# A change to a kernel

A Trainium2 kernel in raw Bass. Each change is traced through the code before it is run; then its result is given, and at the end why.

## The inputs

The reference program's inputs, by name, type and shape:

~~~text
x: float32 [4, 512, 256]
ctx_1024: float32 [4, 512, 256]
fside_BxSxS2_0: float32 [4, 512, 512]
mask_BxSxS2_ik1: int32 [4, 512, 512]
L0_attn_a_param: float32 [256]
L0_attn_w_in: float32 [8, 32, 32]
L0_attn_w_a: float32 [8, 32, 32]
L0_xattn_in_proj_w: float32 [768, 256]
L0_xattn_in_proj_b: float32 [768]
L0_xattn_out_w: float32 [256, 256]
L0_xattn_out_b: float32 [256]
L0_ffn_W_fc: float32 [1024, 256]
L0_ffn_b_fc: float32 [1024]
L0_ffn_A_fc: float32 [16, 256]
L0_ffn_B_fc: float32 [1024, 16]
L0_ffn_W_proj: float32 [256, 1024]
L0_ffn_b_proj: float32 [256]
L0_ffn_A_proj: float32 [16, 1024]
L0_ffn_B_proj: float32 [256, 16]
L1_attn_in_proj_weight: float32 [768, 256]
L1_attn_in_proj_bias: float32 [768]
L1_attn_out_proj_weight: float32 [256, 256]
L1_attn_out_proj_bias: float32 [256]
L1_xattn_wq_k: float32 [256, 256]
L1_xattn_wq_b: float32 [256]
L1_xattn_wk_k: float32 [256, 256]
L1_xattn_wk_b: float32 [256]
L1_xattn_wv_k: float32 [256, 256]
L1_xattn_wv_b: float32 [256]
L1_xattn_wo_k: float32 [256, 256]
L1_xattn_wo_b: float32 [256]
L1_ffn_g1: float32 [256]
L1_ffn_Wq: float32 [256, 256]
L1_ffn_Wdkv: float32 [256, 128]
L1_ffn_Wuk: float32 [128, 256]
L1_ffn_Wuv: float32 [128, 256]
L1_ffn_Wo: float32 [256, 256]
L1_ffn_g2: float32 [256]
L1_ffn_gate_w: float32 [256, 8]
L1_ffn_w1: float32 [8, 256, 512]
L1_ffn_w2: float32 [8, 512, 256]
~~~

## The kernel

This version passes the check below. Parts that the changes do not touch are left out, as marked.

~~~python
import concourse.bass as bass
from concourse import mybir
from contextlib import ExitStack
F32 = mybir.dt.float32
BF16 = mybir.dt.bfloat16
F16 = mybir.dt.float16
I32 = mybir.dt.int32
U32 = mybir.dt.uint32
ALU = mybir.AluOpType
ACT = mybir.ActivationFunctionType
AX = mybir.AxisListType
P = 128
NB, S, D = 4, 512, 256
H, HD = 16, 16
NT = S // P
NC = D // P
G, J = 4, 4
F = 1024
NF = F // P
R = 16
LAT = 128
NE, EH = 8, 512
# ... lines 23 to 34 left out
ROWS = len(Q_PARTS) * HD
Q_SLOPE = ROWS
K_SLOPE = ROWS + 3
ALL_ROWS = ROWS + 9
CLAMPED = {h: (0 if h < 7 else 1 if h < 9 else 2, 2 if h % 2 == 0 else 1) for h in range(11)}
# ... lines 40 to 42 left out
for _h, (_d, _n) in CLAMPED.items():
# ... lines 44 to 46 left out
PACK = [
# ... lines 48 to 54 left out
PACK_AT, _at = {}, 0
for _name, _n in PACK:
    PACK_AT[_name] = (_at, _n)
    _at += _n
PACK_COLS = _at
FFN_AT = PACK_AT["fc"][0]
GATES_END = PACK_AT["l0_qb"][0]
# ... lines 62 to 65 left out
BATCHES = ((0, 1), (2, 3))
TILES = [(2 * S * len(batch) - NE) // P + NE for batch in BATCHES]
# ... lines 68 to 83 stand in the diff
S_BANKS = (0, 1)
T_BANKS = (2, 3, 4)
V_BANK = 5
# ... lines 87 to 89 left out
GROUPED = 2
MAXIMA = 4
# ... lines 92 to 102 left out
    return max(i for i in range(G) if piece_of(u, i) == g)
def corrections(h, q):
# ... lines 105 to 111 stand in the diff
def norm_buffer(n):
    return {0: 0, 2: 0, 5: 0}.get(n, 1)
FIRST_LOADS = {"gates": 1.2, "x0": 2.4, "half": 0.1, "lora": 0.9, "pack": 6.2, "wa": 3.6, "ct": 2.4, "const": 0.6, "x1": 2.4, "k_rows": 0.9,
               "one_rows": 0.3, "ffn": 9.4, "wo": 1.2, "x2": 2.4, "x3": 2.4}
# ... lines 116 to 121 stand in the diff
    first = [("IN", name) for name in FIRST_LOADS]
    loads += [("WS", 0)]
    for u in range(UNITS):
# ... lines 125 to 147 left out
        else:
# ... lines 149 to 151 left out
            if b == BATCHES[batch_of(b)][-1]:
                k = batch_of(b)
                n = TILES[k]
# ... lines 155 to 160 stand in the diff
                    down = [("ED", k, i - 1)]
# ... lines 162 to 169 stand in the diff
            loads += [("CL", u)]
        if b == NB - 1 and a < CAUSAL:
            loads += [("WL", a + 1), ("WS", a + 1)]
# ... lines 173 to 179 left out
        for g in range(G):
            score += [("S", u, g, s, n) for s in range(quads(u)) for n in range(J)] + [("P", u, g)]
            turned += [("M", u, g)]
            for s in range(quads(u)):
                keys += [("T", u, g, s, n) for n in range(J)]
                if a == MASKED:
                    grouped += [("E", u, g, s, 0), ("E", u, g, s, 1)]
                values += [("V", u, g, s)]
            values += [("C", u, g)]
# ... lines 189 to 195 stand in the diff
              "QK": "DVE", "VP": "DVE", "OU": "DVE", "DN": "DVE", "RO": "DVE", "EU": "DVE"}
# ... lines 197 to 200 left out
def late(st):
# ... lines 202 to 207 stand in the diff
        at -= TILES[k]
        k += 1
    return (kind, k, at)
def parts_of(st, rings):
    kind, rest = st[0], st[1:]
    side = []
    ring, banks = (rings["late"], LATE_BANKS) if late(st) else (rings["side"], SIDE_BANKS)
# ... lines 215 to 233 left out
    if kind in ("WL", "WO"):
# ... lines 235 to 265 left out
    if kind == "LS":
        b, n = rest
        src = {0: (("ZT", b), "ACT"), 1: (("OU", b, 1), "DVE"), 2: (("DN", b, 1, 3), "DVE"), 3: (("OU", NB + b, 1), "DVE"),
               4: (("OU", 2 * NB + b, 1), "DVE")}[n]
        return [("DVE", 2.5, [src]), ("POOL", 1.9, [])]
    if kind == "RS":
        b, n = rest
        src = (("LZ", b, 4), "ACT") if n == 5 else (("OU", 3 * NB + b, 1), "DVE")
# ... lines 274 to 284 left out
        src = {(0, 1): ("LZ", b, 0), (1, 0): ("LZ", b, 1), (1, 1): ("LZ", b, 2), (2, 1): ("LZ", b, 3), (3, 1): ("RZ", b, 5)}[a, f]
# ... lines 286 to 315 left out
        room = [(("OP", u - 1, piece_of(u - 1, g), o), "SP") for g in (2 * c, 2 * c + 1)] if u else []
# ... lines 317 to 324 left out
        room = [(("V", u - 2, G - 1, quads(u - 2) - 1), "PE")] if u > 1 else []
# ... lines 326 to 336 left out
        room = {0: [(("DN", NB - 1, 1, 3), "PE")], 1: [(("T", 2 * NB - 1, G - 1, NT - 1, J - 1), "PE")]}
# ... lines 338 to 346 left out
        ring = rings["s"]
        room = [(ring[-len(S_BANKS)], "DVE")] if len(ring) >= len(S_BANKS) else []
# ... lines 349 to 365 left out
        ring = rings["t"]
        room = [(ring[-len(T_BANKS)], "ACT")] if len(ring) >= len(T_BANKS) else []
# ... lines 368 to 370 left out
    if kind == "T":
        u, g, s, n = rest
        a = kind_of(u)
        ring = rings["t"]
        room = [(ring[-len(T_BANKS)], "ACT")] if len(ring) >= len(T_BANKS) else []
# ... lines 376 to 446 left out
    if kind == "SX":
        b, t = rest
        return [("POOL", 2.54, [(("RB", batch_of(b)), "DVE")], 1.3)]
# ... lines 450 to 464 stand in the diff
        if kind == "EU":
            return [("PE", 2 * mm, side + last + [(("EW", k, i, 0), "SP"), (("EH", k, i), "ACT")]),
                    ("ACT", 0.65, [(tile_steps("ED", at - 2), "PE")] if at > 1 else []), ("DVE", 0.72, [])]
# ... lines 468 to 488 stand in the diff
    if kind == "SO":
        b, f = rest
        return [("SP", 0.5, [(("FZ", b, f), "DVE")], 0.45 * len(FINAL[b][f]))]
# ... lines 492 to 498 stand in the diff
       1): 0.2, ("C", 1): 7.9, ("C", 2): -14.3, ("C", 3): -5.2, "R": -0.5, ("R", 0): 0.5, ("R", 2): -1.0, ("R", 3):
       -0.4, "N": -2.6, ("N", 0): 1.4, ("N", 2): 1.2, ("N", 3): 0.2, "WS": -2.8, "CL": 4.8, ("CL", 0): -1.2, "WL":
       -27.1, "ZF": -3.8, ("CL", 2): -24.1, "WO": -5.9, "AL": 6.4, "ML": 4.4, "MN": 1.2, "EW": -7.2, ("EW", 0): 3.2,
# ... lines 502 to 511 left out
    if st[0] in ATTENTION:
        return LAG.get(st[0], 0.0) + LAG.get((st[0], kind_of(st[1])), 0.0)
    if st[0] in EXPERTS:
# ... lines 515 to 520 left out
    ready, free, order, pe_runs = {}, dict.fromkeys(("PE", "DVE", "ACT", "POOL", "SP", "DMA"), 0.0), [], []
# ... lines 522 to 536 left out
        st = strands[i][heads[i]]
        heads[i] += 1
        at = 0.0
# ... lines 540 to 553 left out
        if st[0] in ("M", "T"):
# ... lines 555 to 560 left out
FILL_MM, FILL_SHARE, FILL_FROM, FILL_UPTO, FILL_WINDOW, FILL_BUSY = 0.056, 0.6, 0.4, 40, 3.4, 0.75
def next_of_rings(order):
    rings, items = {"s": [], "t": [], "side": [], "late": [], "v": []}, []
    for i, st in enumerate(order):
        if st[0] == "S":
            rings["s"].append((i, st))
        elif st[0] in ("M", "T"):
# ... lines 568 to 573 left out
def fill(order, ready, pe_runs):
    rings, at = next_of_rings(order), dict.fromkeys(("s", "t", "side", "late", "v"), 0)
    ends = {"s": len(S_BANKS), "t": len(T_BANKS), "side": len(SIDE_BANKS), "late": len(LATE_BANKS), "v": 1}
    lp = [i for i, st in enumerate(order) if st[0] == "GT"][0]
    busy, out, done = [], [], 0
    for i, before, begin, end in pe_runs:
        out += order[done:i]
        done = i
# ... lines 582 to 585 left out
        share = sum(max(0.0, min(e, begin) - max(b, begin - FILL_WINDOW)) for b, e in busy[-60:]) / FILL_WINDOW
# ... lines 587 to 609 left out
COUNT, _n = {}, {}
for _st in ORDER:
    _k = FAMILY.get(_st[0], _st[0])
    _n[_k] = _n.get(_k, 0) + 1
    COUNT[_st] = _n[_k]
# ... lines 615 to 625 left out
def nth(*st):
    return COUNT[st]
def norm_before(st):
    mine = [x for x in NORMS[:NORMS.index(st)] if norm_buffer(x[2]) == norm_buffer(st[2])]
# ... lines 630 to 632 left out
        self.count = 0
    def one(self):
        self.count += 1
        return 1
def decoder(nc, ins, out):
    ctx = ExitStack()
    with ctx:
        def sb(name, shape, dt=F32):
            return ctx.enter_context(nc.sbuf_tensor(name, shape, dt))
        def sem(name):
            return ctx.enter_context(nc.semaphore(name))
        pack = sb("pack", [P, FFN_AT])
# ... lines 645 to 647 left out
        y2 = sb("y2", [P, NT, D])
# ... lines 649 to 653 left out
        ones = sb("ones", [P, 32])
        prob = sb("prob", [P, PROBS, J, S])
        rest = sb("rest", [P, 2, NC, S])
# ... lines 657 to 661 left out
        sums = [sb(f"sums{i}", [P, J * S // P]) for i in range(2)]
# ... lines 663 to 669 stand in the diff
        mrow = [sb(f"mrow{i}", [3 * J, S], BF16) for i in range(2)]
# ... lines 671 to 681 left out
        chosen = sb("chosen", [P, NB, NT, NE], BF16)
# ... lines 683 to 688 stand in the diff
            return va[u % 2][:, t, (HD + 1) * h:(HD + 1) * h + 32]
        def bank(b):
            return ps[:, b * BANK:(b + 1) * BANK]
        def side_bank(*st, i=0):
            if late(st):
                return bank(LATE_BANKS[LATE_AT[st] % len(LATE_BANKS)])
            return bank(SIDE_BANKS[(SIDE_AT[st] + i) % len(SIDE_BANKS)])
# ... lines 696 to 706 left out
        stp = room_b[:, 3072:4096].rearrange("p (c s) -> p c s", c=NC)
# ... lines 708 to 716 stand in the diff
            neg = at[:, 0:1024].bitcast(BF16).rearrange("p (a s) -> p a s", a=NT)
# ... lines 718 to 720 left out
        w1 = [slot[:, 0:NC * EH].rearrange("p (c n) -> p c n", c=NC) for slot in slots]
        w2 = [slot[:, NC * EH:].rearrange("p (m n) -> p m n", m=NH) for slot in slots]
# ... lines 723 to 739 stand in the diff
        def weight(n):
# ... lines 741 to 767 left out
        s_consts = sem("routing_constants_loaded")
        s_zf = sem("places_zeroed")
# ... lines 770 to 781 stand in the diff
        s_exp1 = sem("softplus_logarithm")
        s_prep = sem("decay_scale_ready")
        s_v = sem("vector_steps")
# ... lines 785 to 803 left out
        s_norm = sem("normalised")
        s_lnorm = sem("layer_normalised")
        s_squares = sem("squares_summed")
        s_tr = sem("turned")
        s_xt = sem("feature_major_ready")
        s_xb = sem("bias_added")
# ... lines 810 to 822 left out
        s_va = sem("values_ready")
# ... lines 824 to 831 left out
        s_e = sem("weighed")
        s_pv = sem("values_summed")
# ... lines 834 to 845 left out
        s_zero = sem("zeros_ready")
# ... lines 847 to 855 left out
        s_edc = sem("expert_down_copied")
        s_ea = sem("expert_added")
# ... lines 858 to 867 left out
        def _(sp):
# ... lines 869 to 883 left out
            for st in ORDER:
# ... lines 885 to 901 left out
                elif kind == "OP":
# ... lines 903 to 908 left out
                    rows = slice(J * HD * (g % 2), J * HD * (last % 2 + 1))
# ... lines 910 to 914 left out
                elif kind == "ML":
# ... lines 916 to 926 left out
                    dst, src = masks(b)[2], ("mask", "mask_t", "group")[i]
# ... lines 928 to 943 left out
                elif kind == "R":
# ... lines 945 to 947 left out
                    before = 2 * u + g // 2 - 1
                    if before >= 0:
                        sp.wait_ge(s_o, nth("N", before // 2, before % 2))
                    sp.dma_start(rs[64 * i:64 * i + 64:HD, :], sums[i][:, :]).then_inc(s_rows[i], 16)
# ... lines 952 to 965 stand in the diff
                    slot = at % WEIGHT_SLOTS
# ... lines 967 to 969 left out
                    else:
                        sp.wait_ge(s_max, nth("S", 3 * NB - 1, G - 1, NT - 1, J - 1))
                        sp.wait_ge(s_pv, nth("V", 3 * NB - 1, G - 1, NT - 1))
# ... lines 973 to 975 left out
                    else:
                        sp.dma_start(w2[slot], ins["w2"][bass.ds(e, 1)].rearrange("o p m n -> (o p) m n")).then_inc(s_e2[slot], 16)
                elif kind == "EA":
                    e = st[1]
                    sp.wait_ge(s_t, nth("T", UNITS - 1, G - 1, NT - 1, J - 1))
                    sp.wait_ge(s_s, nth("S", UNITS - 1, G - 1, NT - 1, J - 1))
                    sp.dma_start(of_expert[:, e * NH * D:(e + 1) * NH * D], ins["w2"][e].rearrange("p m n -> p (m n)")).then_inc(s_kept, 16)
                elif kind == "EX":
                    k, i = st[1:]
                    at = tile_at(k, i)
# ... lines 986 to 997 stand in the diff
                    sp.wait_ge(s_norm, nth("FZ", b, f))
                    sp.dma_start(out[b][:, ts, :], x[b][:, ts, :]).then_inc(s_out, 16)
            sp.wait_ge(s_out, 16 * sum(len(parts_) for parts_ in FINAL))
        @block.tensor
        def _(pe):
# ... lines 1003 to 1012 left out
            for st in ORDER:
                kind = st[0]
                if kind == "WU":
# ... lines 1016 to 1023 left out
                    elif r == "v":
                        dst, before = bank(V_BANK), G * new[1] + new[2] - 1
# ... lines 1026 to 1300 left out
        def _(act):
# ... lines 1302 to 1309 left out
            for st in ORDER:
# ... lines 1311 to 1424 left out
                elif kind == "C":
                    u, g = st[1:]
                    i_ = g % 2
                    before = 2 * u + g // 2
# ... lines 1429 to 1444 left out
                elif kind == "EH":
# ... lines 1446 to 1452 left out
                    act.activation(hx[at % 2].rearrange("p c s -> p (c s)"), side_bank(*st)[:, 0:D], ACT.Copy).then_inc(s_hx, 1)
                elif kind == "EU":
# ... lines 1455 to 1458 left out
                    act.activation(eh[at % 2].rearrange("p m s -> p (m s)"), side_bank(*st), ACT.Tanh, scale=0.5).then_inc(s_th, 1)
                elif kind == "ED":
                    at = tile_at(*st[1:])
# ... lines 1462 to 1468 stand in the diff
                pool.memset(va[i][:, :, :].rearrange("p t n -> p (t n)"), 1.0).then_inc(s_set, 1)
            pool.memset(ones[:, 0:HD], 0.0).then_inc(s_set, 1)
            pool.memset(ones[:, HD:32], 1.0).then_inc(s_set, 1)
# ... lines 1472 to 1475 left out
            for st in ORDER:
# ... lines 1477 to 1486 left out
                elif kind in ("LS", "RS"):
                    i_ = norm_buffer(st[2])
                    pool.wait_ge(s_var, COUNT[st])
                    if kind == "RS":
                        pool.tensor_tensor(rstd[:, i_, :], ve[:, i_, :], half[:, :], ALU.pow).then_inc(s_rstd, 1)
                    else:
                        pool.tensor_tensor(rstd[:, i_, :], ve[:, i_, :], half[:, :], ALU.pow).then_inc(s_g, mine.one())
                        pool.wait_ge(s_g, mine.count)
                        pool.tensor_tensor(shift[:, i_, :], mv[:, i_, :, 0], rstd[:, i_, :], ALU.mult).then_inc(s_g, mine.one())
                        pool.wait_ge(s_g, mine.count)
# ... lines 1497 to 1503 stand in the diff
                    pool.wait_ge(s_zf, 16 * len(BATCHES))
# ... lines 1505 to 1532 stand in the diff
                    name = O_BIAS[kind_of(u)] if f else "proj_b"
                    pool.wait_ge(s_tr, nth("TR", u, f, 1))
                    pool.wait_ge(s_tr, nth("TR", u, f, 0))
                    pool.tensor_tensor(x[b][:, :, :], x[b][:, :, :], w(name).rearrange("p (a n) -> p a n", a=1).to_broadcast([P, NT, D]),
                                       ALU.add).then_inc(s_xb, 1)
        @block.vector
        def _(dve):
# ... lines 1540 to 1561 left out
            scale, inv = small[:, 20:22], small[:, 22:24]
            for st in ORDER:
# ... lines 1564 to 1573 left out
                elif kind == "QZ":
                    n, k = st[1:]
                    cut = slice(k * 1024, (k + 1) * 1024)
                    wt, q_, add = w(("fc", "proj")[n])[:, cut], qtmp[k], product[n][:, cut]
# ... lines 1578 to 1680 left out
                elif kind == "VP":
# ... lines 1682 to 1686 left out
                    src = side_bank(*st).rearrange("p (t h d) -> p t h d", t=2, h=H)
# ... lines 1688 to 1694 left out
                elif kind == "S":
                    u, g, s, n = st[1:]
                    a, src, slot = kind_of(u), score_bank(*st), (G * u + g) % MAXIMA
# ... lines 1698 to 1708 left out
                elif kind == "P":
# ... lines 1710 to 1713 left out
                    if G * u + g >= MAXIMA:
                        before = G * u + g - MAXIMA
# ... lines 1716 to 1723 left out
                elif kind == "E":
# ... lines 1725 to 1732 left out
                    two = slice(2 * h, 2 * h + 2)
# ... lines 1734 to 1740 left out
                elif kind == "N":
# ... lines 1742 to 1747 left out
                    dve.tensor_tensor(otc[:, c, :], otc[:, c, :], rinv[:, :], ALU.mult).then_inc(s_o, 1)
                elif kind == "OU":
                    u, v = st[1:]
                    a, b, src = kind_of(u), seq_of(u), side_bank(*st)
                    dst = x[b][:, 2 * v:2 * v + 2, :].rearrange("p t n -> p (t n)")
                    dve.wait_ge(s_ou, COUNT[st])
# ... lines 1754 to 1760 stand in the diff
                        dve.tensor_tensor(dst, src, dst, ALU.add).then_inc(s_res, 1)
                elif kind == "RO":
                    dve.wait_ge(s_ro, COUNT[st])
                    dve.tensor_copy(logit[:, 0, :], side_bank(*st)[:, 0:NT * NE]).then_inc(s_lg, 1)
# ... lines 1765 to 1774 left out
                elif kind == "RK":
# ... lines 1776 to 1780 left out
                    for t in range(NT):
                        other = l3[:, t:t + 1, :].to_broadcast([P, NE, NE])
                        own = l3[:, t, :].rearrange("p (e a) -> p e a", a=1).to_broadcast([P, NE, NE])
# ... lines 1784 to 1789 left out
                        dve.tensor_tensor(r1, r1, w("before"), ALU.mult).then_inc(s_v, mine.one())
# ... lines 1791 to 1806 left out
                elif kind == "RB":
                    k = st[1]
                    bs = BATCHES[k]
                    nt, b0 = NT * len(bs), bs[0]
# ... lines 1811 to 1813 left out
                    many, first, ends = rank[:, 0, 96:96 + NE], rank[:, 0, 96 + NE:96 + 2 * NE], rank[:, 1, 96:96 + NE]
# ... lines 1815 to 1818 left out
                    src = side_bank(*st)
# ... lines 1820 to 1830 left out
                    dve.tensor_tensor_scan(ends, route("one"), many, 0.0, ALU.mult, ALU.add).then_inc(s_v, mine.one())
# ... lines 1832 to 1847 left out
                    for j, which in enumerate((top, low)):
                        dve.tensor_scalar(place[:, j, b0:bs[-1] + 1, :].rearrange("p b t -> p (b t)"), which, -1.0, None, ALU.add).then_inc(s_v, mine.one())
                        dve.tensor_tensor(eq.rearrange(te, e=NE), by_place.rearrange(te, e=NE),
                                          which.rearrange("p (t a) -> p t a", a=1).to_broadcast([P, nt, NE]), ALU.is_equal).then_inc(s_v, mine.one())
                        dve.wait_ge(s_v, mine.count)
                        dve.tensor_tensor(eq, eq, cb, ALU.mult).then_inc(s_v, mine.one())
                        dve.wait_ge(s_v, mine.count)
# ... lines 1855 to 1860 stand in the diff
                                      route("numbers")[:, 0:ng * PACKED].rearrange("p (i a) -> p i a", a=1).to_broadcast([P, ng * PACKED, NE]),
                                      ends.rearrange("p (a e) -> p a e", a=1).to_broadcast([P, ng * PACKED, NE]), ALU.is_ge).then_inc(s_v, mine.one())
                    dve.wait_ge(s_v, mine.count)
                    tile_of, scaled = rank[:, 1, 0:ng * PACKED], rank[:, 0, 0:ng * PACKED]
                    dve.tensor_reduce(tile_of, wide.rearrange("p (i e) -> p i e", e=NE), AX.X, ALU.add).then_inc(s_v, mine.one())
                    dve.wait_ge(s_v, mine.count)
                    dve.tensor_scalar(of_tile[:, tile_at(k, 0):tile_at(k, nk)], tile_of[:, 0:nk], NE - 1.0, None, ALU.min).then_inc(s_v, mine.one())
# ... lines 1868 to 1871 left out
                    dve.tensor_reduce(tile_of[:, 0:ng], scaled.rearrange("p (a i) -> p a i", i=PACKED), AX.X, ALU.add).then_inc(s_v, mine.one())
                    dve.wait_ge(s_v, mine.count)
                    dve.tensor_copy(packed[:, k, 0:ng], tile_of[:, 0:ng]).then_inc(s_route, 1)
                elif kind == "EU":
                    at = tile_at(*st[1:])
# ... lines 1877 to 1902 stand in the diff
                    for t in tiles:
                        dve.bn_aggr(mv[:, 2, t, :], stats[:, 2, t, :]).then_inc(s_v, mine.one())
                    dve.wait_ge(s_v, mine.count)
                    dve.tensor_scalar(ve[:, 2, ts], mv[:, 2, ts, 1], LN_EPS, None, ALU.add).then_inc(s_var, 1)
# ... lines 1907 to 1917 left out
def lay_out(np, i):
    def rows(m):
# ... lines 1920 to 1930 left out
    w0, b0 = i["L0_xattn_in_proj_w"], i["L0_xattn_in_proj_b"]
# ... lines 1932 to 1957 left out
    pack = np.concatenate([p[name].reshape(P, n) for name, n in PACK], 1)
    def tiles(a):
# ... lines 1960 to 1965 left out
        "mask": tiles(i["mask_BxSxS2_ik1"]), "mask_t": tiles(i["mask_BxSxS2_ik1"].transpose(0, 2, 1)),
# ... lines 1967 to 1969 left out
def constants(np):
    bf16 = mybir.dt.np(BF16)
    def in_parts(v, count=3, dtype=bf16):
# ... lines 1973 to 1980 left out
    one = np.ones((3, H, S), bf16)
# ... lines 1982 to 1991 left out
    const = np.concatenate([const, clamp_ident.view(bf16)], 1)
# ... lines 1993 to 1998 stand in the diff
        route[f"run{n}"] = np.broadcast_to(np.where(np.arange(NE * nt) % nt, 1.0, 0.0).astype(np.float32), (P, NE * nt))
    return {"route": np.concatenate([route[name] for name in ROUTE], 1), "k_rows": k_rows, "one_rows": one, "q_rows": np.stack(in_parts(line)), "clamp": clamp, "const": const,
            "half": np.full((P, NT), -0.5, np.float32)}
def kernel(**inputs):
# ... lines 2003 to 2007 left out
    ins = {name: nc.dram_tensor(f"in_{name}", a.shape, mybir.dt.from_np(a.dtype), kind="ExternalInput").ap()
# ... lines 2009 to 2014 left out
~~~

## The check

Each version is built for the chip and then run in the instruction-level simulator with its race detector on. The run must end, and the outputs must be finite and agree with the reference within bounds. A version can fail by a data race, a semaphore race, a deadlock, NaN or inf, wrong values, a read of memory that it has not written, or a refusal by the build. The simulator fills memory that was never written with NaN and refuses most reads of bytes that still belong to an earlier tile.

## Change 1, to the kernel above

~~~diff
--- before.py
+++ after.py
@@ -68,16 +68,19 @@
 WEIGHT_SLOTS = 3
 KEPT_FROM = 10
 PACKED = 8
-GATHERS = 4
+MARKS = 4
+WIDE = D + MARKS
+TRASH = 2
+TOGETHER = 2
 ROUTE, _at = {}, 0
-for _name, _n in [("tri", P // 2), ("ones", P // 2), ("numbers", -(-max(TILES) // PACKED) * PACKED), ("powers", PACKED), ("one", NE)] + [
+for _name, _n in [("tri", P // 2), ("ones", P // 2), ("numbers", -(-max(TILES) // PACKED) * PACKED), ("powers", PACKED), ("one", NE), ("rows", NB * NT), ("own", max(TILES))] + [
         (f"run{_n}", NE * NT * _n) for _n in sorted({len(_batch) for _batch in BATCHES})]:
     ROUTE[_name] = (_at, _n)
     _at += _n
 ROUTE_COLS = _at
-XIN_AT = GATES_END + ROUTE_COLS
-GATHER_AT = XIN_AT + 2 * D
-assert GATHER_AT + GATHERS * D <= PACK_AT["m_lat"][0]
+XIN_AT = ROUTE_COLS
+BACK_AT = XIN_AT + 2 * WIDE
+assert BACK_AT + TOGETHER * 2 * D <= PACK_AT["m_lat"][0]
 WINDOW, ALIBI, MASKED, CAUSAL = range(4)
 UNITS = 4 * NB
 QUADS = {WINDOW: 1, ALIBI: NT, MASKED: NT, CAUSAL: NT}
@@ -105,7 +108,7 @@
     first, n = CLAMPED.get(h, (NT, 0))
     return [(d, CLAMP_AT[h] + m * (S - first * P) + (d - first) * P) for d in range(first, q + 1) for m in range(n)]
 FAMILY = {"RS": "LS", "FS": "LS", "FZ": "RZ"}
-FINAL = [[(0, 1, 2, 3)]] * (NB - 1) + [[(0, 1, 2), (3,)]]
+FINAL = [[(0, 1, 2, 3)]] * (NB - 2) + [[(0, 1), (2, 3)]] * 2
 NORM_AFTER = {WINDOW: 1, ALIBI: 3, MASKED: 4}
 def batch_of(b):
     return [k for k, batch in enumerate(BATCHES) if b in batch][0]
@@ -116,6 +119,7 @@
 def streams():
     before, later, ops, score, turned, keys, grouped, values, recips, normal = ([] for _ in range(10))
     context = []
+    marks = []
     mask, loads, outs, routes, rows, experts, weights, sums, quant, ffn, kept, added, normed = ([] for _ in range(13))
     quant += [("LP", n, k) for n in range(2) for k in range(4)] + [("QM",), ("QS",)]
     quant += [("QZ", n, k) for n in range(2) for k in range(2)]
@@ -155,6 +159,7 @@
                 routes += [("RB", k)] + [("SX", c, t) for c in BATCHES[k] for t in range(NT)]
                 weights += [("EW", k, i, j) for i in range(n) for j in range(2) if not j or tile_at(k, i) < KEPT_FROM]
                 rows += [("EX", k, i) for i in range(n)]
+                marks += [("EI", k, i) for i in range(n)]
                 experts += [("EH", k, 0), ("EU", k, 0), ("EH", k, 1)]
                 for i in range(1, n):
                     turn = [("EH", k, i + 1)] if i + 1 < n else []
@@ -162,8 +167,8 @@
                     experts += [("EU", k, i)] + (turn + down if late(("EU", k, i)) else down + turn)
                 experts += [("ED", k, n - 1)]
                 for c in BATCHES[k]:
-                    sums += [("CG", c, t) for t in range(NT)]
-                    added += [("CA", c, t) for t in range(NT)]
+                    sums += [("CG", c, t) for t in range(0, NT, TOGETHER)]
+                    added += [("CA", c, t) for t in range(0, NT, TOGETHER)]
                     for f in range(len(FINAL[c])):
                         normed += [("FS", c, f), ("FZ", c, f), ("SO", c, f)]
         if a in (WINDOW, MASKED) and u:
@@ -189,7 +194,7 @@
             recips += [("R", u, g)]
         normal += [("N", u, 0), ("N", u, 1)]
     kept += [("EA", e) for e in range(NE)]
-    return [first, kept, added, normed, ops, turned, values, recips, normal, loads, outs, mask, weights, rows, context, before, later, routes, sums, grouped,
+    return [first, kept, added, normed, ops, turned, values, recips, normal, loads, outs, mask, weights, rows, marks, context, before, later, routes, sums, grouped,
             keys, score, quant, ffn, experts]
 SIDE_KINDS = ("LP", "GT", "TR", "LT", "QK", "VP", "OU", "UP", "DN", "HT", "RO", "RB", "EH", "EU", "ED")
 FREES_SIDE = {"LP": "ACT", "GT": "ACT", "ZT": "ACT", "TR": "ACT", "LT": "ACT", "UP": "ACT", "HT": "ACT", "EH": "ACT", "ED": "ACT", "RB": "DVE",
@@ -202,6 +207,8 @@
     return st[0] in ("EH", "EU", "ED") and tile_at(*st[1:]) >= KEPT_FROM
 def tile_at(k, i):
     return sum(TILES[:k]) + i
+def nth_back(b, t):
+    return (NT * BATCHES[batch_of(b)].index(b) + t) // TOGETHER
 def tile_steps(kind, at):
     k = 0
     while at >= TILES[k]:
@@ -450,15 +457,17 @@
     if kind == "EA":
         last = (UNITS - 1, G - 1, NT - 1, J - 1)
         return [("SP", 0.8, [(("T",) + last, "PE"), (("S",) + last, "PE")], 1.6)]
-    if kind in ("EW", "EX", "EH", "EU", "ED"):
+    if kind in ("EW", "EX", "EI", "EH", "EU", "ED"):
         k, i = rest[:2]
         at = tile_at(k, i)
         if kind == "EW":
             room = [(tile_steps(("EU", "ED")[rest[2]], at - WEIGHT_SLOTS), "PE")] if at >= WEIGHT_SLOTS else []
             return [("SP", 1.0, [(("RB", k), "DVE"), (("V", 3 * NB - 1, G - 1, NT - 1), "PE")] + room, 1.6)]
         if kind == "EX":
-            room = [(tile_steps("EH", at - 2), "PE")] if at > 1 else []
+            room = [(tile_steps("EH", at - 2), "PE"), (tile_steps("EI", at - 2), "DVE")] if at > 1 else []
             return [("SP", 0.5, [(("SX", BATCHES[k][-1], NT - 1), "POOL")] + room, 0.6)]
+        if kind == "EI":
+            return [("DVE", 0.55, [(("EX", k, i), "SP")] + ([(tile_steps("ED", at - 2), "POOL")] if at > 1 else []))]
         last = [(("S", UNITS - 1, G - 1, NT - 1, J - 1), "DVE"), (("C", UNITS - 1, G - 1), "ACT")] if late(st) else []
         if kind == "EH":
             return [("PE", 0.3, side + last + [(("EX", k, i), "SP")]), ("ACT", 0.4, [(tile_steps("EU", at - 2), "PE")] if at > 1 else [])]
@@ -468,21 +477,21 @@
         down = [(("EW", k, i, 1), "SP")] if at < KEPT_FROM else [(("EA", NE - 1), "SP")]
         more = 0.0 if at < KEPT_FROM else 0.8 if at == KEPT_FROM or i % PACKED == 0 else 0.2
         return [("PE", 2 * mm + more, side + last + down + [(("EU", k, i), "DVE")]),
-                ("ACT", 0.45, [(tile_steps("ED", at - 2), "SP")] if at > 1 else []), ("SP", 0.5, [], 0.6)]
+                ("ACT", 0.45, [(("EI", k, i), "DVE")] + ([(tile_steps("ED", at - 2), "POOL")] if at > 1 else [])), ("POOL", 1.27, [], 0.6)]
     if kind == "CG":
         b, t = rest
         k = batch_of(b)
-        done = [(("ED", k, TILES[k] - 1), "SP"), (("ED", k, TILES[k] - 2), "SP")]
-        i = NT * BATCHES[k].index(b) + t
+        done = [(("ED", k, TILES[k] - 1), "POOL"), (("ED", k, TILES[k] - 2), "POOL")]
+        i = nth_back(b, t)
         done += [(("XB", 3 * NB - 1, 1), "POOL")] if k == 0 and i == 0 else []
-        done += [(("CA", BATCHES[k][(i - 2) // NT], (i - 2) % NT), "DVE")] if k == 0 and i > 1 else []
-        return [("POOL", 2.54, done, 1.3)]
+        done += [(("CA", BATCHES[k][(i - 1) * TOGETHER // NT], (i - 1) * TOGETHER % NT), "DVE")] if k == 0 and i else []
+        return [("SP", 0.5, done, 1.6)]
     if kind == "CA":
-        return [("DVE", 1.0, [(("CG",) + rest, "POOL")])]
+        return [("DVE", 1.4, [(("CG",) + rest, "SP")])]
     if kind == "FS":
         b, f = rest
         n = len(FINAL[b][f])
-        return [("DVE", 0.2 + 0.5 * n, [(("CA", b, FINAL[b][f][-1]), "DVE")]), ("POOL", 1.04, [])]
+        return [("DVE", 0.2 + 0.5 * n, [(("CA", b, FINAL[b][f][-TOGETHER]), "DVE")]), ("POOL", 1.04, [])]
     if kind == "FZ":
         b, f = rest
         return [("DVE", 0.35 * len(FINAL[b][f]), [(("FS", b, f), "POOL")])]
@@ -492,7 +501,7 @@
     raise ValueError(kind)
 HOP = 0.15
 LANDING = 1.9
-EXPERTS = ("EW", "EX", "EH", "EU", "ED", "SX", "CG", "CA")
+EXPERTS = ("EW", "EX", "EI", "EH", "EU", "ED", "SX", "CG", "CA")
 ATTENTION = ("S", "P", "M", "T", "E", "V", "C", "R", "N", "QK", "SL", "VP", "OP", "OU", "TR", "CL")
 LAG = {"IN": -20.0, "EA": -0.7, "CA": -12.3, ("CA", 0): 2.3, ("CA", 1): 13.4, "FZ": 0.1, "SO": 1.0, "OP": -5.1, ("OP",
        0): -26.6, ("OP", 1): 4.2, ("OP", 2): -7.2, ("OP", 3): 4.9, ("M", 3): -0.3, "C": -30.1, ("C", 0): 7.2, ("V",
@@ -663,7 +672,7 @@
         wa = sb("wa", [P, QKVO])
         room_a = sb("room_a", [P, 4096])
         room_b = sb("room_b", [P, 4096])
-        room_h = sb("room_h", [P, 4096])
+        room_h = sb("room_h", [P, NB * NT * WIDE])
         mx = sb("mx", [P, MAXIMA, NT, J])
         mr = sb("mr", [P, NT, J])
         mp = sb("mp", [P, MAXIMA, NT, 3, J], BF16)
@@ -683,6 +692,9 @@
         place = sb("place", [P, 2, NB, NT], U32)
         share = sb("share", [P, 2, NB, NT])
         of_tile = sb("of_tile", [P, sum(TILES)], U32)
+        is_first = sb("is_first", [P, 2])
+        row_share = sb("row_share", [P, 2])
+        row_back = sb("row_back", [P, 2], U32)
         packed = sb("packed", [P, len(BATCHES), -(-max(TILES) // PACKED)], U32)
         ps = ctx.enter_context(nc.psum_tensor("ps", [P, 8 * BANK], F32))
         def values(u, t, h):
@@ -708,9 +720,11 @@
         clamp = room_b[:, 0:CLAMP_COLS // 2].bitcast(F16)
         xg = [x[b][:, :, :].rearrange("p t n -> p (t n)").rearrange("p (c s) -> p c s", c=NC) for b in range(NB)]
         yt = y[:, :, :].rearrange("p t n -> p (t n)").rearrange("p (c s) -> p c s", c=NC)
-        hid = room_h[:, :].rearrange("p (m s) -> p m s", m=NF)
-        weighed = room_h[:, :].rearrange("p (i j s) -> p i j s", i=GROUPED, j=J)
-        h2 = [room_h[:, b * 1024:(b + 1) * 1024].rearrange("p (t n) -> p t n", t=NT) for b in range(NB)]
+        hid = room_h[:, 0:NF * S].rearrange("p (m s) -> p m s", m=NF)
+        weighed = room_h[:, 0:GROUPED * J * S].rearrange("p (i j s) -> p i j s", i=GROUPED, j=J)
+        h2_marks = room_h[:, :].rearrange("p (b t n) -> p b t n", b=NB, t=NT)
+        h2_rows = [h2_marks[:, b, :, :] for b in range(NB)]
+        h2 = [rows[:, :, 0:D] for rows in h2_rows]
         ht = y2[:, :, :].rearrange("p t n -> p (t n)").rearrange("p (c s) -> p c s", c=NC)
         def masks(b):
             at = room_a if b % 2 == 0 else room_b
@@ -723,17 +737,18 @@
         eh = [room_b[:, 2048 + i * EH:2048 + (i + 1) * EH].rearrange("p (m s) -> p m s", m=NH) for i in range(2)]
         hx = [room_b[:, 3072 + i * D:3072 + (i + 1) * D].rearrange("p (c s) -> p c s", c=NC) for i in range(2)]
         outr = [room_b[:, 3584 + i * D:3584 + (i + 1) * D] for i in range(2)]
-        xin = [pack[:, XIN_AT + i * D:XIN_AT + (i + 1) * D] for i in range(2)]
+        xin = [pack[:, XIN_AT + i * WIDE:XIN_AT + (i + 1) * WIDE] for i in range(2)]
         kept_rows = prob[:, :, :, :].rearrange("p i j s -> p (i j s)")
-        late_rows = [kept_rows[:, i * D:(i + 1) * D] for i in range(2 * NT * len(BATCHES[-1]))]
-        gathered = [pack[:, GATHER_AT + i * D:GATHER_AT + (i + 1) * D] for i in range(GATHERS)]
+        back = [pack[:, BACK_AT:BACK_AT + TOGETHER * 2 * D]]
+        back += [kept_rows[:, i * TOGETHER * 2 * D:(i + 1) * TOGETHER * 2 * D] for i in range(NT * len(BATCHES[-1]) // TOGETHER)]
+        back = [rows.rearrange("p (t j n) -> p t j n", t=TOGETHER, j=2) for rows in back]
         rank = ct[:, 1, :].rearrange("p (a n) -> p a n", a=2)
         def route(name):
             at, n = ROUTE[name]
-            return pack[:, GATES_END + at:GATES_END + at + n]
+            return pack[:, at:at + n]
         tri, all_ones = route("tri").bitcast(BF16), route("ones").bitcast(BF16)
-        xs = [nc.dram_tensor(f"sorted_{k}", (n * P, D), F32, kind="Internal").ap() for k, n in enumerate(TILES)]
-        ys = [nc.dram_tensor(f"expert_out_{k}", (n * P, D), F32, kind="Internal").ap() for k, n in enumerate(TILES)]
+        xs = [nc.dram_tensor(f"sorted_{k}", (n * P, WIDE), F32, kind="Internal").ap() for k, n in enumerate(TILES)]
+        ys = nc.dram_tensor("expert_out", (TRASH + 2 * NB * S, D), F32, kind="Internal").ap()
         lora = prob[0:R, :, :, :].rearrange("p i j s -> p (i j s)")[:, 0:2 * (D + F)]
         product = [room_h[:, 2048 * n:2048 * (n + 1)] for n in range(2)]
         qtmp = [z[:, :, :].rearrange("p t n -> p (t n)") for z in (y, y2)]
@@ -770,12 +785,13 @@
         s_sx = [sem(f"batch_{k}_sorted") for k in range(len(BATCHES))]
         s_ex = [sem(f"sorted_tokens_{i}_loaded") for i in range(2)]
         s_eo = [sem(f"expert_out_{i}_stored") for i in range(2)]
-        s_cg = [sem(f"expert_out_{i}_gathered") for i in range(GATHERS)]
+        s_cg = sem("expert_out_back")
         s_md = [sem(f"maximum_{i}_in_operand") for i in range(2)]
         s_spread = [sem(f"sums_{i}_spread") for i in range(2)]
         s_packed = [sem(f"heads_{i}_packed") for i in range(2)]
         s_rows = [sem(f"reciprocals_{i}_in_rows") for i in range(2)]
-        s_late = [sem(f"expert_out_of_last_{i}_gathered") for i in range(NT * len(BATCHES[-1]))]
+        s_late = [sem(f"expert_out_of_last_{i}_back") for i in range(NT * len(BATCHES[-1]) // TOGETHER)]
+        s_ei = sem("rows_and_shares_of_tile_ready")
         s_out = sem("stored")
         s_set = sem("buffers_set")
         s_sp = sem("softplus_begun")
@@ -952,14 +968,15 @@
                 elif kind == "ZF":
                     k = st[1]
                     sp.wait_ge(s_zero, 1)
-                    sp.dma_start(xs[k].rearrange("(i p) n -> p i n", p=P), y2[:, 0:1, :].to_broadcast([P, TILES[k], D])).then_inc(s_zf, 16)
+                    sp.dma_start(xs[k].rearrange("(i p) n -> p i n", p=P),
+                                 y2[:, :, :].rearrange("p t n -> p (t n)")[:, 0:WIDE].rearrange("p (a n) -> p a n", a=1).to_broadcast([P, TILES[k], WIDE])).then_inc(s_zf, 16)
                 elif kind == "RC":
                     sp.wait_ge(s_hid, nth("UP", NB - 1, NF - 1))
                     sp.wait_ge(s_f, nth("QK", 2 * NB - 1, 1, 1))
                     sp.wait_ge(s_va, nth("VP", 2 * NB - 1, 1))
                     sp.wait_ge(s_xb, nth("XB", 2 * NB - 1, 0))
                     sp.wait_ge(s_xb, nth("XB", 2 * NB - 1, 1))
-                    sp.dma_start(pack[:, GATES_END:GATES_END + ROUTE_COLS], ins["route"]).then_inc(s_consts, 16)
+                    sp.dma_start(pack[:, 0:ROUTE_COLS], ins["route"]).then_inc(s_consts, 16)
                 elif kind == "EW":
                     k, i, j = st[1:]
                     at = tile_at(k, i)
@@ -986,12 +1003,24 @@
                     sp.wait_ge(s_sx[k], 16 * 2 * NT * len(BATCHES[k]))
                     if at > 1:
                         sp.wait_ge(s_eh, at - 1)
+                        sp.wait_ge(s_ei, 2 * (at - 1))
                     sp.dma_start(xin[at % 2], xs[k][i * P:(i + 1) * P, :]).then_inc(s_ex[at % 2], 16)
-                elif kind == "ED":
-                    k, i = st[1:]
-                    at = tile_at(k, i)
-                    sp.wait_ge(s_edc, at + 1)
-                    sp.dma_start(ys[k][i * P:(i + 1) * P, :], outr[at % 2]).then_inc(s_eo[at % 2], 16)
+                elif kind == "CG":
+                    b, t = st[1:]
+                    k = batch_of(b)
+                    for i in range(2):
+                        sp.wait_ge(s_eo[i], 16 * ((sum(TILES[:k + 1]) + 1 - i) // 2))
+                    if k == 0 and nth_back(b, t) == 0:
+                        sp.wait_ge(s_va, nth("VP", 3 * NB - 1, 1))
+                        sp.wait_ge(s_xb, nth("XB", 3 * NB - 1, 1))
+                    elif k == 0:
+                        sp.wait_ge(s_ea, COUNT["CA", BATCHES[0][(nth_back(b, t) - 1) * TOGETHER // NT], (nth_back(b, t) - 1) * TOGETHER % NT])
+                    elif nth_back(b, t) == 0:
+                        sp.wait_ge(s_pv, nth("V", UNITS - 1, G - 1, NT - 1))
+                    at = TRASH + 2 * (S * b + P * t)
+                    rows = ys[at:at + 2 * P * TOGETHER, :].rearrange("(t p j) n -> p t (j n)", t=TOGETHER, j=2)
+                    into = back[1 + nth_back(b, t)] if k else back[0]
+                    sp.dma_start(into.rearrange("p t j n -> p t (j n)"), rows).then_inc(s_late[nth_back(b, t)] if k else s_cg, 16)
                 elif kind == "SO":
                     b, f = st[1:]
                     ts = slice(FINAL[b][f][0], FINAL[b][f][-1] + 1)
@@ -1462,7 +1491,8 @@
                     act.wait_ge(s_ed, at + 1)
                     if at > 1:
                         act.wait_ge(s_eo[at % 2], 16 * (at // 2))
-                    act.activation(outr[at % 2], side_bank(*st)[:, 0:D], ACT.Copy).then_inc(s_edc, 1)
+                    act.wait_ge(s_ei, 2 * (at + 1))
+                    act.activation(outr[at % 2], side_bank(*st)[:, 0:D], ACT.Identity, scale=row_share[:, at % 2:at % 2 + 1]).then_inc(s_edc, 1)
         @block.gpsimd
         def _(pool):
             for i in range(2):
@@ -1497,7 +1527,7 @@
                         pool.tensor_scalar(shift[:, i_, :], shift[:, i_, :], -1.0, None, ALU.mult).then_inc(s_rstd, 1)
                 elif kind == "ZF" and st[1] == 0:
                     pool.wait_ge(s_quant, nth("QZ", 1, 1))
-                    pool.memset(y2[:, 0, :], 0.0).then_inc(s_zero, 1)
+                    pool.memset(y2[:, :, :].rearrange("p t n -> p (t n)")[:, 0:WIDE], 0.0).then_inc(s_zero, 1)
                 elif kind == "SX":
                     b, t = st[1:]
                     k = batch_of(b)
@@ -1505,28 +1535,14 @@
                     pool.wait_ge(s_route, k + 1)
                     pool.wait_ge(s_norm, nth("RZ", b, 6))
                     for j in range(2):
-                        pool.indirect_dma_start(xs[k][:, :], bass.IndirectOffsetOnAxis(place[:, j, b, t:t + 1], 0), h2[b][:, t, :],
+                        pool.indirect_dma_start(xs[k][:, :], bass.IndirectOffsetOnAxis(place[:, j, b, t:t + 1], 0), h2_rows[b][:, t, :],
                                                 None).then_inc(s_sx[k], 16)
-                elif kind == "CG":
-                    b, t = st[1:]
-                    k = batch_of(b)
-                    for i in range(2):
-                        pool.wait_ge(s_eo[i], 16 * ((sum(TILES[:k + 1]) + 1 - i) // 2))
-                    if st == ("CG", BATCHES[0][0], 0):
-                        pool.wait_ge(s_va, nth("VP", 3 * NB - 1, 1))
-                        pool.wait_ge(s_xb, nth("XB", 3 * NB - 1, 1))
-                    if st == ("CG", BATCHES[1][0], 0):
-                        pool.wait_ge(s_pv, nth("V", UNITS - 1, G - 1, NT - 1))
-                    for j in range(2):
-                        source = bass.IndirectOffsetOnAxis(place[:, j, b, t:t + 1], 0)
-                        if k == 0:
-                            at = 2 * (nth("CG", b, t) - 1) + j
-                            if at >= GATHERS:
-                                pool.wait_ge(s_ea, at - GATHERS + 1)
-                            pool.indirect_dma_start(gathered[at % GATHERS], None, ys[k][:, :], source).then_inc(s_cg[at % GATHERS], 16)
-                        else:
-                            at = NT * BATCHES[k].index(b) + t
-                            pool.indirect_dma_start(late_rows[2 * at + j], None, ys[k][:, :], source).then_inc(s_late[at], 16)
+                elif kind == "ED":
+                    at = tile_at(*st[1:])
+                    pool.wait_ge(s_ei, 2 * (at + 1))
+                    pool.wait_ge(s_edc, at + 1)
+                    pool.indirect_dma_start(ys[:, :], bass.IndirectOffsetOnAxis(row_back[:, at % 2:at % 2 + 1], 0), outr[at % 2],
+                                            None).then_inc(s_eo[at % 2], 16)
                 elif kind == "XB":
                     u, f = st[1:]
                     b = seq_of(u)
@@ -1754,7 +1770,8 @@
                     if a == CAUSAL:
                         if b == 0:
                             dve.wait_ge(s_pv, nth("V", 3 * NB - 1, G - 1, NT - 1))
-                        dve.tensor_tensor(h2[b][:, 2 * v:2 * v + 2, :].rearrange("p t n -> p (t n)"), src, dst, ALU.add)
+                        two = slice(2 * v, 2 * v + 2)
+                        dve.tensor_tensor(h2[b][:, two, :], src.rearrange("p (t n) -> p t n", t=2), x[b][:, two, :], ALU.add)
                         dve.scalar_tensor_tensor(dst, dst, 2.0, src, ALU.mult, ALU.add).then_inc(s_res, 1)
                     else:
                         dve.wait_ge(s_xb, nth("XB", u, 1))
@@ -1855,6 +1872,14 @@
                         dve.tensor_reduce(share[:, j, b0:bs[-1] + 1, :].rearrange("p b t -> p (b t)"), eq.rearrange(te, e=NE), AX.X, ALU.add
                                           ).then_inc(s_v, mine.one())
                         dve.wait_ge(s_v, mine.count)
+                    mine_marks = h2_marks[:, b0:bs[-1] + 1, :, D:WIDE]
+                    for b in bs:
+                        dve.wait_ge(s_norm, nth("RZ", b, 6))
+                    dve.tensor_copy(mine_marks[:, :, :, 0], route("rows").rearrange("p (b t) -> p b t", b=NB)[:, b0:bs[-1] + 1, :]).then_inc(s_v, mine.one())
+                    dve.tensor_copy(mine_marks[:, :, :, 1], place[:, 0, b0:bs[-1] + 1, :]).then_inc(s_v, mine.one())
+                    dve.tensor_copy(mine_marks[:, :, :, 2], share[:, 1, b0:bs[-1] + 1, :]).then_inc(s_v, mine.one())
+                    dve.tensor_tensor(mine_marks[:, :, :, 3], share[:, 0, b0:bs[-1] + 1, :], share[:, 1, b0:bs[-1] + 1, :],
+                                      ALU.subtract).then_inc(s_v, mine.one())
                     nk, ng = TILES[k], -(-TILES[k] // PACKED)
                     wide = rank[:, 0, 0:ng * PACKED * NE]
                     dve.tensor_tensor(wide.rearrange("p (i e) -> p i e", e=NE),
@@ -1877,26 +1902,34 @@
                     slot = eh[at % 2].rearrange("p m s -> p (m s)")
                     dve.wait_ge(s_th, at + 1)
                     dve.scalar_tensor_tensor(slot, slot, 1.0, side_bank(*st), ALU.add, ALU.mult).then_inc(s_es, 1)
+                elif kind == "EI":
+                    k, i = st[1:]
+                    at = tile_at(k, i)
+                    marks, mine_only = xin[at % 2][:, D:WIDE], slice(at % 2, at % 2 + 1)
+                    dve.wait_ge(s_ex[at % 2], 16 * (at // 2 + 1))
+                    if at > 1:
+                        dve.wait_ge(s_eo[at % 2], 16 * (at // 2))
+                    dve.tensor_scalar(is_first[:, mine_only], marks[:, 1:2], route("own")[:, i:i + 1], None, ALU.is_equal).then_inc(s_v, mine.one())
+                    dve.wait_ge(s_v, mine.count)
+                    dve.scalar_tensor_tensor(row_back[:, mine_only], is_first[:, mine_only], -1.0, marks[:, 0:1], ALU.mult, ALU.add).then_inc(s_ei, 1)
+                    dve.scalar_tensor_tensor(row_share[:, mine_only], is_first[:, mine_only], marks[:, 3:4], marks[:, 2:3], ALU.mult, ALU.add).then_inc(s_ei, 1)
                 elif kind == "CA":
                     b, t = st[1:]
-                    for j in range(2):
-                        n = 2 * (nth("CA", b, t) - 1) + j
-                        if batch_of(b) == 0:
-                            at = 2 * (nth("CG", b, t) - 1) + j
-                            src = gathered[at % GATHERS]
-                            dve.wait_ge(s_cg[at % GATHERS], 16 * (at // GATHERS + 1))
-                        else:
-                            at = NT * BATCHES[1].index(b) + t
-                            src = late_rows[2 * at + j]
-                            dve.wait_ge(s_late[at], 32)
-                        if j:
-                            dve.wait_ge(s_ea, n)
-                        dve.scalar_tensor_tensor(x[b][:, t, :], src, share[:, j, b, t:t + 1], x[b][:, t, :], ALU.mult, ALU.add).then_inc(s_ea, 1)
+                    if batch_of(b) == 0:
+                        src = back[0]
+                        dve.wait_ge(s_cg, 16 * (nth_back(b, t) + 1))
+                    else:
+                        src = back[1 + nth_back(b, t)]
+                        dve.wait_ge(s_late[nth_back(b, t)], 16)
+                    dst = x[b][:, t:t + TOGETHER, :]
+                    dve.tensor_tensor(dst, dst, src[:, :, 0, :], ALU.add).then_inc(s_v, mine.one())
+                    dve.wait_ge(s_v, mine.count)
+                    dve.tensor_tensor(dst, dst, src[:, :, 1, :], ALU.add).then_inc(s_ea, 1)
                 elif kind == "FS":
                     b, f = st[1:]
                     tiles = FINAL[b][f]
                     ts = slice(tiles[0], tiles[-1] + 1)
-                    dve.wait_ge(s_ea, 2 * nth("CA", b, tiles[-1]))
+                    dve.wait_ge(s_ea, nth("CA", b, tiles[-TOGETHER]))
                     for t in tiles:
                         dve.bn_stats(stats[:, 2, t, :], x[b][:, t, :]).then_inc(s_v, mine.one())
                     dve.wait_ge(s_v, mine.count)
@@ -1993,6 +2026,8 @@
     ones = np.ones((P, P))
     route = {"tri": np.triu(ones, 1).astype(bf16).view(np.float32), "ones": ones.astype(bf16).view(np.float32),
              "numbers": np.broadcast_to(np.arange(ROUTE["numbers"][1], dtype=np.float32), (P, ROUTE["numbers"][1])),
+             "rows": 2.0 * P * np.arange(NB * NT, dtype=np.float32)[None, :] + 2.0 * np.arange(P, dtype=np.float32)[:, None] + TRASH + 1.0,
+             "own": 1.0 * P * np.arange(max(TILES), dtype=np.float32)[None, :] + np.arange(P, dtype=np.float32)[:, None],
              "powers": np.broadcast_to(np.float32(NE) ** np.arange(PACKED, dtype=np.float32), (P, PACKED)), "one": np.ones((P, NE), np.float32)}
     for n in {len(batch) for batch in BATCHES}:
         nt = NT * n
~~~

### Trace

1. The hunks, in order.
- Constants: `GATHERS` goes; `MARKS`, `WIDE` = 260, `TRASH` = 2, `TOGETHER` = 2 arrive. The route gains "rows" and "own" and moves to pack column 0; `XIN_AT` and `BACK_AT` follow.
- `FINAL`: batches 2 and 3 are stored in two halves.
- Streams and planner: `EI` steps, paired `CG`/`CA`, ED's last part on POOL, CG on SP.
- `room_h` grows to 4160 columns; `is_first`, `row_share`, `row_back` are new; `h2` is strided.
- `xs` is 260 wide; one `ys` serves both batches; `back` replaces the gather buffers.
- Semaphores: one `s_cg`, four `s_late`, new `s_ei`.
- SP: ZF, RC, EX, CG. ACT: ED scales. POOL: ZF memset, SX, ED scatter. DVE: OU, marks in RB, EI, CA, FS. Host: two tables.

2. Pack columns. `TILES` is (2048 - 8)//128 + 8 = 23 per batch pair. The route is 64+64+24+8+8+16+23+64 = 271 columns. xin covers 271..791 and back[0] covers 791..1815, guarded by `assert BACK_AT + TOGETHER * 2 * D <= PACK_AT["m_lat"][0]`. Can a weight still be read when overwritten? RC waits for UP of the last batch, QK, VP and XB of 2*NB-1, and the first CG waits for VP and XB of 3*NB-1. The gate columns 0..`GATES_END` are newly overwritten; their readers are in left-out lines, though the load is named "gates" and listed first. No printed line contradicts the order. `w("before")` in RK has an unprinted column.

3. Marks. Who writes columns 256..259 of each h2 row before SX reads them? The four DVE operations in RB follow `dve.wait_ge(s_v, mine.count)`, which closes the share and place writes. The later wait after `wide` covers all four, and `packed` then raises `s_route`, on which SX waits. The added waits on RZ(b,6) precede them. Could RZ come after RB on the DVE and hang? SX already needed RZ(b,6) while its planned dependency is RB alone, so the planner treats RB as following that norm; the intermediate lines are left out. Earlier tenants of these bytes, `weighed` among them, are released by OU's wait on the last masked V.

4. Values in a tile. "rows" holds 2*(128*(4b+t)+p)+3. For token b=0,t=0,p=0: first copy gives 2, second gives 3. For b=3,t=3,p=127: 2*2047+3 = 4097, so 4096 and 4097; `ys` has 2+4096 = 4098 rows, in bounds. An empty slot has zero marks, so its row is 0 and its share is 0. The exception would be own = 0 at tile 0, partition 0 being empty, giving -1; the first non-empty expert begins at place 0, so that slot holds a token. Shares: first copy gives s1+(s0-s1) = s0, second gives s1.

5. Reading back. CG takes `"(t p j) n -> p t (j n)"` from at = 2+2*(512b+128t): row at+256t'+2p+j, matching step 4. Every token row of the pair is written by exactly two scatters, so no unwritten row is read. back has 1+4 entries; `nth_back` runs 0..3. back[1..4] take 4*1024 columns of prob, the same 4096 as sixteen rows of 256 before.

6. EI reuse. Tile 0: waits `s_ex[0]` 16, then `s_ei` reaches 2. Tile 2: waits `s_eo[0]` ≥ 16, meaning scatter 0 has finished reading row_back and outr; ACT's read of row_share preceded it. Tile 45: waits `s_ex[1]` 16*23 and `s_eo[1]` 16*22. EX for tile 2 waits `s_ei` ≥ 2 and `s_eh` ≥ 1, so xin[0] is free on both readers. The is_first producer is followed by a wait before its consumers.

7. Operands. Scalars in EI are [P,1] fp32 in SBUF, as is ACT's scale. The indirect scatter's offset is U32. GpSimd touches no PSUM. OU has a single PSUM input per instruction. No illegal operand appears.

8. Counts. CG of k=0 waits `s_eo[0]` ≥ 16*12 and `s_eo[1]` ≥ 16*11; tiles 0..22 are twelve even and eleven odd. Tile 24 cannot increment early because ACT waits for 16*12 before releasing it. `s_cg`: CG n+1 waits on CA n through `s_ea`, and CA n waited for 16n, so different transfers never share a wait. `s_late[i]` takes one 16. `s_ea` is one per CA; FS asks for CA at t = 2, or t = 0 for the half (0,1). Stores total 1+1+2+2 = 6, as the final wait asks.

9. Deadlock. EI depends on EX and ED(at-2); ED's ACT part depends on EI; CG depends on the last two EDs and, for k=0 after the first, on the previous CA. All are given to the planner, and each points backward. Moving ED's wait from SP to POOL removes no wait: `s_edc` is still awaited before the scatter.

10. ZF now also reads y2 columns 256..259. Is the next y2 writer ordered after the transfer? The memset waits on QZ(1,1), the transfer on `s_zero`. The later writers' waits are left out, so this stays with unseen lines; tile 1's first columns are the sole growth.

11. Scatters into `ys`. ED(at) and ED(at-1) may be in flight together; both may write row 0 for empty slots (2944 slots hold 2048 entries). Is this a reported race? Nothing orders these two writes; the Trainium skill's DMA page says two DMAs through one engine are not ordered. The content of row 0 is never read, because CG starts at row 2, so no value depends on it. The passing SX already issues two scatters each over `xs[k][:, :]` unordered, so whole-tensor overlap between such scatters is not refused; whether equal data-dependent rows are is not shown. Likewise CG of batch 0 reads rows 2..2049 while batch 1's scatters name all of `ys`, though their token rows start at 2050 and the trash row is 0. The bytes are disjoint.

12. CA. Two adds on dst with a wait between, `s_ea` on the second; FS waits before bn_stats. Data of back arrive under `s_cg` or `s_late`. back[0] is overwritten only after `s_ea`, which follows both reads. This closes.

13. Weighing. No certain fault was found. The riskiest access is the unordered scatter into shared `ys`, with its common trash row and batch 0's concurrent read; the token rows are disjoint, and CG's `at = TRASH + 2 * (S * b + P * t)` keeps every read off row 0. A data race there is the main residual risk, followed by the overwritten gate columns. The forecast is a pass.

Verdict before the run: it passes the check (chance of passing: 64 in 100).

### Result

The version failed with a data race.

~~~text
RaceCondition: Single-core race (core 0)
WRITE(expert_out) without proper synchronization with prior op WRITE(expert_out) that updates expert_out_1_stored to 48, but this WRITE only waited on expert_out_1_stored >= 32. Both are SDMA packets (numbered per (queue, engine) ring, over the whole run, in the order their producers registered them): prior is packet #21 on SWDGE queue 0 (qPoolDynamic) engine 15; current is packets on SWDGE queue 0 (qPoolDynamic) engines 8,9,10,11,12,13,14,15 (#22 on engine 0): one is a single packet on engine 15 and the other is sprayed over several engines, of which that one is not known to move, alone, the  [cut]
Prior Instruction I-23524 :  PL DMACopy out=[dt.float32@expert_out_set:[[256, 4098], [1, 256]]] in=[dt.float32@room_b_set+3840:[[4096, 128], [1, 256]], dt.uint32@row_back_set+1:[[2, 128], [1, 1]], R[Pool_last_index_23522]] queue=qPoolDynamic mode=Copy oob_is_err=True cce_op=AluOpType.bypass single_packet=False ant_dge_precooked=False  update:S[expert_out_1_stored]+=16
Current Instruction I-23529 :  PL DMACopy out=[dt.float32@expert_out_set:[[256, 4098], [1, 256]]] in=[dt.float32@room_b_set+3584:[[4096, 128], [1, 256]], dt.uint32@row_back_set:[[2, 128], [1, 1]], R[Pool_last_index_23527]] queue=qPoolDynamic mode=Copy oob_is_err=True cce_op=AluOpType.bypass single_packet=False ant_dge_precooked=False  update:S[expert_out_0_stored]+=16
~~~

## Trying a fix

Step 11 found this fault: tiles 5 and 6 scatter into `expert_out`, and both send empty slots to row 0. The current scatter knows only `expert_out_1_stored` >= 32, while the prior one raises it to 48. Each scatter has to wait for its predecessor. The message is cut after "alone, the".

~~~diff
--- before.py
+++ after.py
@@ -1542,4 +1542,6 @@
                     pool.wait_ge(s_ei, 2 * (at + 1))
                     pool.wait_ge(s_edc, at + 1)
+                    if at:
+                        pool.wait_ge(s_eo[(at - 1) % 2], 16 * ((at + 1) // 2))
                     pool.indirect_dma_start(ys[:, :], bass.IndirectOffsetOnAxis(row_back[:, at % 2:at % 2 + 1], 0), outr[at % 2],
                                             None).then_inc(s_eo[at % 2], 16)
~~~

Tile `at` now waits for all (at + 1) // 2 scatters of the other parity: tile 6 waits for 48, tile 45 for 16 * 23 on `s_eo[0]`. The awaited scatter is already issued by the same queue, so no deadlock arises, and the next increment of that semaphore follows the wait. No space is added. Remaining risk lies in the later tiles, the reads in CG beside the scatters of the second pair, and the values, which the first run never reached. Chance of passing: 80 in 100.

The patched version passed the check.

The pass confirms that ordering each scatter after the one before ends the reported race; it was not run on a chip. "Each scatter has to wait for its predecessor" is false as a must: rows not shared by two tiles, given out through `row_back`, would serve too. The wait also holds back full tiles, which share no row, and gives up the overlap of neighbouring scatters. A tile still repeats row 0 inside one scatter.

## Why change 1 failed

Two unordered writes to the same bytes are a data race in the check, whether or not anything reads them; the DMA page likewise gives no order between the writes of two DMAs on one queue. Before the change, ED stored each tile to its own slice, `ys[k][i * P:(i + 1) * P, :]`, so two stores in flight shared no byte. The message does not print the shared row; row 0 follows from the zero marks.

By the code a chip would lose nothing here: CG starts reading at `TRASH`, so row 0 is never read (not run).

The trace in hindsight. Step 11 found the pair: "both may write row 0 for empty slots" and "Nothing orders these two writes". It then discounted it because "The content of row 0 is never read", but the message objects to two unordered writes and names no reader.

Its comparison with SX did not carry over. Those scatters name all of `xs[k]`, but their `place` indices are separate slots, so their passing says nothing about two scatters that share an index, which the step itself called "not shown". The printed zero marks and the waits on `s_eo`, kept apart for even and odd tiles, were enough to show before the run that two scatters in flight can share row 0.

Step 11 also left out that one tile repeats row 0 inside a single DMA; the DMA page asks for unique indices there, and says one writer's data stays.

The counts in steps 2, 5, 6 and 8 hold on recount, except one phrase of step 5: a token row is not "written by exactly two scatters". Each token has two rows, and each row has one write. Batch 0's read beside batch 1's scatters, which step 11 also raised, did not fail: the patched version keeps that pattern.

To carry over. When a contiguous store becomes an indirect scatter with a shared dump row, check whether two scatters in flight can both hit that row: the race check objects to the unordered writes even if nobody reads the bytes.
